# A change to a kernel

A Trainium2 kernel in raw Bass. Each change is traced through the code before it is run; then its result is given, and at the end why.

## The inputs

From the reference program:

~~~python
kernel_name = 'mk_decoder_preln_d4_seqx_r8_3357f6'
~~~

The reference program's inputs, by name, type and shape:

~~~text
x: float32 [8, 128, 128]
ctx_1024: float32 [8, 128, 128]
mask_BxSxS2_bf0: bool [8, 128, 128]
L0_attn_Wq: float32 [128, 1024]
L0_attn_Wkv: float32 [128, 64]
L0_attn_null_kv: float32 [64]
L0_attn_Wout: float32 [1024, 128]
L0_xattn_Wk: float32 [128, 128]
L0_xattn_bk: float32 [128]
L0_xattn_Wq: float32 [128, 128]
L0_xattn_bq: float32 [128]
L0_xattn_Wv: float32 [128, 128]
L0_xattn_bv: float32 [128]
L0_xattn_W1: float32 [128, 512]
L0_xattn_b1: float32 [512]
L0_xattn_W2: float32 [512, 128]
L0_xattn_b2: float32 [128]
L0_ffn_w_gate: float32 [512, 128]
L0_ffn_w_up: float32 [512, 128]
L0_ffn_w_down: float32 [128, 512]
L1_attn_in_proj_w: float32 [644, 128]
L1_attn_conv_w: float32 [384, 4]
L1_attn_conv_b: float32 [384]
L1_attn_init_states: float32 [4, 64, 64]
L1_attn_dt_bias: float32 [4]
L1_attn_A_log: float32 [4]
L1_attn_D: float32 [4]
L1_attn_norm_w: float32 [256]
L1_attn_out_proj_w: float32 [128, 256]
L1_xattn_wq_w: float32 [128, 128]
L1_xattn_wq_b: float32 [128]
L1_xattn_wk_w: float32 [128, 128]
L1_xattn_wk_b: float32 [128]
L1_xattn_wv_w: float32 [128, 128]
L1_xattn_wv_b: float32 [128]
L1_xattn_wo_w: float32 [128, 128]
L1_xattn_wo_b: float32 [128]
L1_ffn_router_scale: float32 [128]
L1_ffn_router_w: float32 [128, 8]
L1_ffn_gating_w: float32 [8, 2, 256, 128]
L1_ffn_linear_w: float32 [8, 256, 128]
L1_ffn_per_expert_scale: float32 [8]
L2_attn_Wq: float32 [128, 768]
L2_attn_Wk: float32 [128, 768]
L2_attn_Wv: float32 [128, 1536]
L2_attn_Wg: float32 [128, 1536]
L2_attn_Wo: float32 [1536, 128]
L2_attn_conv_q: float32 [768, 4]
L2_attn_conv_k: float32 [768, 4]
L2_attn_conv_v: float32 [1536, 4]
L2_attn_Wgk: float32 [128, 12]
L2_attn_Wb: float32 [128, 12]
L2_attn_b_b: float32 [12]
L2_attn_A_log: float32 [12]
L2_attn_dt_bias: float32 [12]
L2_attn_g_norm_weight: float32 [128]
L2_xattn_w_q: float32 [128, 128]
L2_xattn_b_q: float32 [128]
L2_xattn_w_k: float32 [128, 128]
L2_xattn_b_k: float32 [128]
L2_xattn_w_v: float32 [128, 128]
L2_xattn_b_v: float32 [128]
L2_xattn_w_o: float32 [128, 128]
L2_xattn_b_o: float32 [128]
L2_ffn_router_w: float32 [64, 128]
L2_ffn_correction_bias: float32 [64]
L2_ffn_up_w: float32 [64, 128, 64]
L2_ffn_down_w: float32 [64, 64, 128]
L2_ffn_shared_up_w: float32 [128, 256]
L2_ffn_shared_down_w: float32 [256, 128]
L3_attn_w_r: float32 [128, 128]
L3_attn_w_k: float32 [128, 128]
L3_attn_w_v: float32 [128, 128]
L3_attn_w_g: float32 [128, 128]
L3_attn_w_o: float32 [128, 128]
L3_attn_time_maa_k: float32 [128]
L3_attn_time_maa_v: float32 [128]
L3_attn_time_maa_r: float32 [128]
L3_attn_time_maa_g: float32 [128]
L3_attn_time_decay: float32 [16]
L3_attn_time_faaaa: float32 [16]
L3_attn_ln_g: float32 [128]
L3_attn_ln_b: float32 [128]
L3_xattn_Wq: float32 [128, 128]
L3_xattn_Wk: float32 [128, 128]
L3_xattn_Wv: float32 [128, 128]
L3_xattn_Wo: float32 [128, 128]
L3_ffn_W1: float32 [8, 128, 512]
L3_ffn_b1: float32 [8, 512]
L3_ffn_W2: float32 [8, 512, 128]
L3_ffn_b2: float32 [8, 128]
L3_ffn_Wr: float32 [128, 8]
L3_ffn_br: float32 [8]
~~~

## The kernel

This version passes the check below. Parts that the changes do not touch are left out, as marked.

~~~python
import numpy as np
import concourse.bass as bass
from concourse import mybir
F32 = mybir.dt.float32
BF16 = mybir.dt.bfloat16
U8 = mybir.dt.uint8
ALU = mybir.AluOpType
ACT = mybir.ActivationFunctionType
X = mybir.AxisListType.X
B, T, D = 8, 128, 128
H, HD = 16, 8
TOK = B * T
HALF = 512
# ... lines 14 to 34 left out
class Stage:
    def __init__(self, nc, name):
        self.nc, self.name = nc, name
        self.scope = nc.cleanup_on_exit()
    def __enter__(self):
        self.scope.__enter__()
        return self
    def __exit__(self, *exc):
        self.scope.__exit__(*exc)
    def sb(self, name, shape, dtype=F32):
        return self.nc.alloc_sbuf_tensor(f"{self.name}_{name}", shape, dtype)
    def sem(self, name):
        return self.nc.alloc_semaphore(f"{self.name}_{name}")
class Pack:
    def __init__(self, tile, places, loaded):
        self.tile, self.places, self.loaded = tile, places, loaded
# ... lines 51 to 62 left out
def layer_norm(nc, g, st, loads, awaited):
    norm = Norm(nc, g, st, name="first_")
    with nc.Block() as block:
        @block.sync
        def _(sp):
            start_loads(sp, loads, awaited)
        @block.vector
        def _(dve):
            for half in range(2):
                norm.take_moments(dve, half)
            for half in range(2):
                norm.scale(dve, half)
        @block.gpsimd
        def _(pool):
            for half in range(2):
                norm.invert(pool, half)
        @block.tensor
        def _(pe):
            for half in range(2):
                norm.turn(pe, half, g.bank[half])
        @block.scalar
        def _(act):
            for half in range(2):
                norm.keep(act, half, g.bank[half])
def start_loads(sp, loads, awaited):
    for pack, source in loads:
# ... lines 89 to 123 stand in the diff
                    nc.vector.tensor_copy(g.corner_bf[part, :], g.ident[part, part])
                nc.vector.tensor_copy(g.causal_bf[:, 0, :], g.const["neg_causal"])
                nc.vector.tensor_copy(g.shifted_bf[:, 0, :], g.const["neg_shifted"])
                nc.vector.tensor_reduce(g.in_group[:], g.const["head"].rearrange("p (i r) -> p r i", r=4), X, ALU.add)
            @block.gpsimd
            def _(pool):
                nc.gpsimd.memset(g.norm_scratch[4][:], -0.5)
class Norm:
    def __init__(self, nc, g, st, ahead=False, name="norm_"):
        self.nc, self.g = nc, g
        name = "ahead_" if ahead else name
        (self.var_ready, self.rstd_ready, self.h_ready, self.turned, self.hT_kept) = (
            st.sem(name + s) for s in ("var_ready", "rstd_ready", "h_ready", "turned", "hT_kept"))
# ... lines 137 to 145 left out
    def take_moments(self, dve, half, eps=1e-5):
# ... lines 147 to 172 left out
    def turn(self, pe, half, bank):
        if half < self.kept:
            return
        for j in range(4):
            if half >= self.scaled:
                pe.wait_ge(self.h_ready, 4 * (half - self.scaled) + j + 1)
            last = self.nc.tensor.transpose(bank[:, j * T:(j + 1) * T], self.g.h[:, 4 * half + j, :], self.g.ident)
        last.then_inc(self.turned, 1)
    def await_turned(self, engine, half):
        if half >= self.kept:
            engine.wait_ge(self.turned, half + 1 - self.kept)
    def keep(self, act, half, bank):
# ... lines 185 to 187 left out
        self.nc.scalar.activation(self.g.hT[:, half * HALF:(half + 1) * HALF], bank[:], ACT.Copy).then_inc(self.hT_kept, 1)
# ... lines 189 to 191 left out
def multi_query_attention(nc, g, w, st):
    NH, DH, Q = 16, 64, 4
    UNITS = B * NH // Q
    SCALE = DH ** -0.5
    W = T + 2
# ... lines 197 to 200 left out
    p, pT, oT = st.sb("p", [T, 4, Q, W]), st.sb("pT", [T, 3, Q * T]), st.sb("oT", [128, 4, 2 * T])
    (made, kept_act, kept_dve, null_ready, null_done, scored, shifted, exped, inverted, normed, turned, pT_kept_act,
     pT_kept_dve, mixed, oT_kept, projected, added) = (
        st.sem(s) for s in ("made", "kept_act", "kept_dve", "null_ready", "null_done", "scored", "shifted", "exped",
                            "inverted", "normed", "turned", "pT_kept_act", "pT_kept_dve", "mixed", "oT_kept",
                            "projected", "added"))
    bank = g.bank
    tps, oT_bank, out_bank = bank[6], bank[7][:, 0:2 * T], bank[7][:, 2 * T:3 * T]
    KV0, VAL0, KV1, VAL1 = 1, 7, 12, 21
    Q0 = (2, 4, 5, 6, 8, 9, 10, 11)
    Q1 = tuple(range(13, 21))
    BY_ACT = (0, 2, 3, 5, 8, 10, 13, 15, 17, 19)
    BY_DVE = (1, 4, 6, 7, 9, 11, 12, 14, 16, 18, 20, 21)
    MADE = tuple(i for i in range(22) if i not in (0, 3))
    def part(i):
        return bank[4 + i % 4]
    def await_kept(engine, i):
        if i in BY_ACT:
            engine.wait_ge(kept_act, BY_ACT.index(i) + 1)
        else:
            engine.wait_ge(kept_dve, BY_DVE.index(i) + 1)
    def await_pT(engine, m):
        engine.wait_ge(pT_kept_dve if m % 2 else pT_kept_act, m // 2 + 1)
    def queries(i):
        j, half = (Q0.index(i), 0) if i in Q0 else (Q1.index(i), 1)
        return qT[:, j, half * HALF:(half + 1) * HALF]
# ... lines 227 to 231 left out
    with nc.Block() as block:
        @block.sync
        def _(sp):
            start_loads(sp, st.loads, [])
        @block.gpsimd
        def _(pool):
            nc.gpsimd.memset(causal[:, T:W], 0.0)
            nc.gpsimd.tensor_copy(causal[:, 0:T], g.causal_bf[:, 0, :]).then_inc(null_ready, 1)
            pool.wait_ge(w.loaded, 16)
            nc.gpsimd.tensor_tensor(kvT[:, :, T], bc(w["null2"][:, 0], 1, B), bc(w["null2"][:, 1], 1, B), ALU.add)
            nc.gpsimd.tensor_tensor(kvT[:, :, T + 1], bc(w["null2"][:, 0], 1, B), bc(w["null2"][:, 1], 1, B), ALU.add)
            nc.gpsimd.tensor_tensor(null_wide[:], bc(w["null2"][:, 0], 1, T), bc(w["null2"][:, 1], 1, T),
                                    ALU.add).then_inc(null_ready, 1)
            norm.invert(pool, 0)
            norm.invert(pool, 1)
            for m in range(UNITS):
                pool.wait_ge(inverted, m + 1)
                nc.gpsimd.tensor_tensor(p[:, m % 4, :, 0:T], p[:, m % 4, :, 0:T], bc(inv[:, m % 4, :], 2, T),
                                        ALU.mult).then_inc(normed, 1)
                if m == 25:
                    ahead.invert(pool, 0)
        @block.tensor
        def _(pe):
            def make(i, lhsT, half):
                if i >= 4:
                    await_kept(pe, i - 4)
                nc.tensor.matmul(part(i)[:], lhsT, g.hT[:, half * HALF:(half + 1) * HALF], start=True, stop=True).then_inc(made, 1)
# ... lines 259 to 268 left out
            def scores(s):
# ... lines 270 to 280 left out
                if s >= 3:
                    pe.wait_ge(exped, s - 2)
# ... lines 283 to 292 left out
            def turn(m):
# ... lines 294 to 296 left out
                for i in range(Q):
                    last = nc.tensor.transpose(tps[:, i * T:(i + 1) * T], p[:, m % 4, i, 0:T], g.ident)
                last.then_inc(turned, 1)
            def mix(m):
                await_pT(pe, m)
                if m >= 1:
                    pe.wait_ge(oT_kept, m)
                if m >= 3:
                    pe.wait_ge(added, (m - 1) // 2)
                for a in range(2):
                    last = nc.tensor.matmul(oT_bank[64 * a:64 * a + 64, :], kv[:, m // 4, :],
                                            pT[:, m % 3, 2 * a * T:2 * (a + 1) * T], start=True, stop=True)
                last.then_inc(mixed, 1)
            def project(h):
                pe.wait_ge(oT_kept, min(2 * h + 3, UNITS))
                if h >= 1:
                    pe.wait_ge(added, h)
                for m in (2 * h, 2 * h + 1):
                    for j in range(2):
                        pair = 2 * (m % 4) + j
                        last = nc.tensor.matmul(out_bank, oT[:, m % 4, j * T:(j + 1) * T],
                                                w["wout"][:, pair * D:(pair + 1) * D],
                                                start=(m % 2 == 0 and j == 0), stop=(m % 2 == 1 and j == 1))
                last.then_inc(projected, 1)
            pe.wait_ge(w.loaded, 16)
            pe.wait_ge(null_ready, 2)
            for j in range(NH // 2):
# ... lines 324 to 339 left out
            scores(1)
            make_queries(Q0[7])
            make(KV1, w["wkv2"], 1)
            for i in Q1:
                make_queries(i)
            make_values(VAL1, 1)
            for s in range(2, UNITS + 6):
                if s % 2 == 1 and 0 <= s - 7:
                    project((s - 7) // 2)
                if s < UNITS:
                    scores(s)
                if 0 <= s - 4 < UNITS:
                    mix(s - 4)
                if s - 2 < UNITS:
                    turn(s - 2)
                if s == 32:
                    pe.wait_ge(exped, 30)
                    ahead.turn(pe, 0, bank[4])
        @block.scalar
        def _(act):
            def keep_hT(half):
                act.wait_ge(norm.turned, half + 1)
                nc.scalar.activation(g.hT[:, half * HALF:(half + 1) * HALF], part(3 * half)[:], ACT.Copy).then_inc(kept_act, 1)
            def keep_queries(i):
                act.wait_ge(made, MADE.index(i) + 1)
                nc.scalar.activation(queries(i), part(i)[:], ACT.Copy).then_inc(kept_act, 1)
            def weigh(s):
                act.wait_ge(shifted, s + 1)
                if s >= 4:
                    act.wait_ge(turned, s - 3)
# ... lines 370 to 376 left out
                last.then_inc(exped, 1)
            def keep_turned(m):
                act.wait_ge(turned, m + 1)
                if m >= 3:
                    act.wait_ge(mixed, m - 2)
                nc.scalar.activation(pT[:, m % 3, :], tps[:], ACT.Copy).then_inc(pT_kept_act, 1)
# ... lines 383 to 394 left out
            for s in range(2, UNITS + 2):
                if s < UNITS:
                    weigh(s)
                if s % 2 == 0:
                    keep_turned(s - 2)
                if s == 32:
                    ahead.keep(act, 0, bank[4])
        @block.vector
        def _(dve):
            def keep_keys(i, half):
                dve.wait_ge(made, MADE.index(i) + 1)
                nc.vector.tensor_copy(keys(half), rows_of(part(i)[:], 4)).then_inc(kept_dve, 1)
            def keep_queries(i):
# ... lines 408 to 418 left out
            def invert(m):
                dve.wait_ge(exped, m + 1)
                nc.vector.reciprocal(inv[:, m % 4, :], sums[:, m % 4, :]).then_inc(inverted, 1)
            def keep_turned(m):
                dve.wait_ge(turned, m + 1)
                if m >= 3:
                    dve.wait_ge(mixed, m - 2)
                nc.vector.tensor_copy(pT[:, m % 3, :], tps[:]).then_inc(pT_kept_dve, 1)
            def keep_mixed(m):
                dve.wait_ge(mixed, m + 1)
                if m >= 4:
                    dve.wait_ge(projected, (m - 4) // 2 + 1)
                nc.vector.tensor_copy(oT[:, m % 4, :], oT_bank).then_inc(oT_kept, 1)
# ... lines 432 to 437 stand in the diff
            norm.scale(dve, 1)
            keep_keys(KV0, 0)
            dve.wait_ge(null_done, 1)
# ... lines 441 to 457 left out
            for s in range(2, UNITS + 6):
                if s % 2 == 1 and 0 <= s - 7:
                    add((s - 7) // 2)
                if s % 2 == 0 and 0 <= s - 3 < UNITS:
                    keep_turned(s - 3)
                if s < UNITS:
                    find_shift(s)
                if 2 <= s - 1 < UNITS:
                    invert(s - 1)
                if 0 <= s - 4 < UNITS:
# ... lines 468 to 471 left out
                if s == 29:
                    dve.wait_ge(norm.turned, 2)
                    ahead.scale(dve, 0)
    g.norm_scaled, g.norm_kept = 1, 1
def small_head_attention(nc, g, w, st, scale, keys_from, shared_mask=None, per_sequence=False, out_weight=None):
# ... lines 477 to 479 left out
    FIRST = HALF // 2 if split else HALF
# ... lines 481 to 484 left out
    shift, kT, minus = st.sb("shift", [128, 4]), st.sb("kT", [128, HALF]), st.sb("minus", [128, 4, T])
    slots = values[:].rearrange("p b (j s) (t d) -> p (b j) (s t) d", s=2, d=HD)[:, :, 0::5, :]
    counters = values[:].rearrange("p b (j s) d -> p (b j) (s d)", s=2)[:, :, 2 * HD::4 * HD + 1]
    qT, oT = st.sb("qT", [128, TOK]), st.sb("oT", [128, TOK])
# ... lines 489 to 491 left out
    (cleared, shift_ready, minus_ready, places_ready, mask_ready, copies_ready, mask_made, mask_kept, q_made, q_kept, k_made, k_made_too, k_kept, k_kept_by_dve, k_kept_too,
     kT_kept, v_made, v_kept, biased, scored, topped, top_turned, topT_kept, flipped, exped, mixed, raw_kept, turned,
     normed, o_turned, oT_kept, projected, added) = (
        st.sem(s) for s in ("cleared", "shift_ready", "minus_ready", "places_ready", "mask_ready", "copies_ready", "mask_made", "mask_kept", "q_made",
# ... lines 496 to 498 left out
    bank = g.bank
# ... lines 500 to 509 left out
    turned_bank, out_bank = bank[4], bank[5][:, 0:D]
# ... lines 511 to 515 left out
    with nc.Block() as block:
        @block.sync
        def _(sp):
            start_loads(sp, st.loads, [])
        @block.gpsimd
        def _(pool):
# ... lines 522 to 529 left out
            pool.wait_ge(w.loaded, 16)
# ... lines 531 to 562 left out
        def _(pe):
# ... lines 564 to 595 left out
            def scores(n):
# ... lines 597 to 608 left out
                if n >= 4:
                    pe.wait_ge(oT_kept, n - 3)
# ... lines 611 to 631 left out
            def flip_scores(n):
# ... lines 633 to 638 left out
                if n >= 1:
                    pe.wait_ge(exped, G * n)
                if n >= 2:
                    pe.wait_ge(normed, n - 1)
                if n >= 4 and out_weight is not None:
                    pe.wait_ge(added, n - 3)
# ... lines 645 to 664 left out
            def mix_values(n):
                pe.wait_ge(exped, G * (n + 1))
# ... lines 667 to 675 left out
            def turn_out(n):
# ... lines 677 to 679 left out
                if n >= 1:
                    pe.wait_ge(oT_kept, n)
                nc.tensor.transpose(o_bank, o[:].rearrange("p m s d -> p (m s d)"), g.ident).then_inc(o_turned, 1)
            def turn_top(n):
                pe.wait_ge(topped, G * (n + 1))
                nc.tensor.transpose(top_bank, top[:], g.ident).then_inc(top_turned, 1)
            def project(n):
                pe.wait_ge(oT_kept, n + 1)
                if n + 3 < B:
                    pe.wait_ge(exped, G * (n + 3) + 2)
                if n >= 1:
                    pe.wait_ge(added, n)
                nc.tensor.matmul(out_bank, oT[:, n * T:(n + 1) * T], out_weight, start=True, stop=True).then_inc(projected, 1)
            def turn_mixed(n):
                pe.wait_ge(raw_kept, n + 1)
                if n + 1 < B:
                    pe.wait_ge(exped, G * (n + 1) + 1)
# ... lines 697 to 700 left out
                last.then_inc(turned, 1)
            pe.wait_ge(w.loaded, 16)
# ... lines 703 to 873 left out
def attention_with_mlp(nc, g, w, st):
    NJ = 4
    bank = g.bank
    oT, hid = small_head_attention(nc, g, w, st, 1.0, g.hT, shared_mask=g.shifted_bf[:, 0, :])
# ... lines 878 to 882 left out
        def _(pool):
            ahead.invert(pool, 0)
        @block.tensor
        def _(pe):
            for m in range(2 * NJ):
                j, half = m % NJ, m // NJ
                if m >= 6:
                    pe.wait_ge(kept, m - 5)
                if m == 5:
                    ternary.average(pe, bank[7])
                nc.tensor.matmul(bank[m % 6][:], w["w1"][:, j * 128:(j + 1) * 128],
                                 oT[:, half * HALF:(half + 1) * HALF], start=True, stop=True).then_inc(up, 1)
            for b in range(B):
                if b % 4 == 0:
                    pe.wait_ge(kept, NJ * (b // 4 + 1))
                if b == 4:
                    pe.wait_ge(ternary.unit_ready, 1)
                for j in range(NJ):
                    last = nc.tensor.matmul(bank[6 + b // 4][:, (b % 4) * D:(b % 4 + 1) * D],
                                            hid[:, j, b * T:(b + 1) * T], w["w2"][:, j * D:(j + 1) * D],
                                            start=(j == 0), stop=(j == NJ - 1))
                if b % 4 == 3:
                    last.then_inc(down, 1)
        @block.scalar
        def _(act):
            for m in range(2 * NJ):
                j, half = m % NJ, m // NJ
                act.wait_ge(up, m + 1)
                nc.scalar.activation(hid[:, j, half * HALF:(half + 1) * HALF], bank[m % 6][:], ACT.Gelu,
                                     bias=w["b1"][:, j:j + 1]).then_inc(kept, 1)
        @block.vector
        def _(dve):
            def add(half):
                b = slice(4 * half, 4 * half + 4)
                dve.wait_ge(down, half + 1)
                nc.vector.tensor_tensor(g.x[:, b, :], g.x[:, b, :], rows_of(bank[6 + half][:], 4), ALU.add)
            ternary.sum_rows(dve)
            nc.vector.tensor_tensor(g.x[:], g.x[:], bc(w["b2"], 1, B), ALU.add)
            ternary.round_weights(dve, bank[7])
            dve.drain()
            add(0)
            dve.drain()
            ahead.take_moments(dve, 0)
            add(1)
# ... lines 927 to 956 left out
class SoftmaxRouter:
    E = 8
    def __init__(self, nc, g, w, st):
        self.nc, self.g, self.w = nc, g, w
        E = self.E
# ... lines 962 to 964 left out
        self.made, self.centered, self.exped, self.routed, self.combine_turned, self.combT_kept, self.biases = (
            st.sem(s) for s in ("made", "centered", "exped", "routed", "combine_turned", "combT_kept", "biases"))
# ... lines 967 to 993 left out
        for half in range(2):
# ... lines 995 to 1020 left out
        for half in range(2):
            b = slice(4 * half, 4 * half + 4)
            self.nc.vector.tensor_tensor(self.g.x[:, b, :], self.g.x[:, b, :], rows_of(self.g.bank[6 + half][:], 4), ALU.add)
class RenormedRouter:
    E = 8
    def __init__(self, nc, g, w, st):
        self.nc, self.g, self.w = nc, g, w
        E = self.E
# ... lines 1029 to 1033 left out
        self.power_set, self.squared, self.rms_ready, self.router_ready, self.made, self.centered, self.exped = (
            st.sem(s) for s in ("power_set", "squared", "rms_ready", "router_ready", "made", "centered", "exped"))
# ... lines 1036 to 1090 left out
class GroupedRouter:
    E, G, SCALE = 64, 8, 2.5
    def __init__(self, nc, g, w, st):
        self.nc, self.g, self.w = nc, g, w
        E, G = self.E, self.G
# ... lines 1096 to 1180 left out
def many_experts(nc, g, w, st):
    SHARED, TILES, AHEAD, BATCH, RING = 2, 32, 20, 4, 3
    PER_HALF = SHARED + TILES
    UNITS = 2 * PER_HALF
    norm, route = Norm(nc, g, st), GroupedRouter(nc, g, w, st)
    bank = g.bank
# ... lines 1187 to 1190 left out
    shares = nc.dram_tensor("L2_ffn_shares", (route.E, 2, HALF), F32).ap()
    (hidden, relued, squared, weighed, summed, y_kept, y_turned, share_turned, share_kept, share_written) = (
        st.sem(s) for s in ("hidden", "relued", "squared", "weighed", "summed", "y_kept", "y_turned", "share_turned",
                            "share_kept", "share_written"))
# ... lines 1195 to 1197 left out
        half, j = k // PER_HALF, k % PER_HALF
        return half, j < SHARED, (TILES + j if j < SHARED else j - SHARED)
    def weighed_before(k):
        half, j = k // PER_HALF, k % PER_HALF
        return TILES * half + max(j - SHARED, 0)
    with nc.Block() as block:
        @block.sync
        def _(sp):
# ... lines 1206 to 1208 left out
            def load_shares(m):
# ... lines 1210 to 1212 left out
                source = shares[2 * BATCH * q:2 * BATCH * (q + 1), half, :].rearrange("(j e) t -> e j t", e=2)
# ... lines 1214 to 1226 left out
        def _(pool):
            norm.invert(pool, 0)
            norm.invert(pool, 1)
        @block.tensor
        def _(pe):
# ... lines 1232 to 1257 left out
            pe.wait_ge(w.loaded, 16)
# ... lines 1259 to 1281 left out
        def _(act):
# ... lines 1283 to 1290 left out
            def keep_shares(half):
                act.wait_ge(share_turned, half + 1)
                nc.scalar.activation(shareT[:, half, :], bank[6 + half][0:route.E, :], ACT.Copy).then_inc(share_kept, 1)
            def keep_outputs(half):
                act.wait_ge(summed, PER_HALF * (half + 1))
                act.wait_ge(share_written, 32)
                nc.scalar.activation(yT[:, half, :], out[half][:], ACT.Copy).then_inc(y_kept, 1)
# ... lines 1298 to 1313 left out
        def _(dve):
# ... lines 1315 to 1326 left out
            dve.wait_ge(w.loaded, 16)
# ... lines 1328 to 1349 left out
def gated_experts(nc, g, w, st):
    E, TILES = 8, 2
    norm, route = Norm(nc, g, st), RenormedRouter(nc, g, w, st)
    bank = g.bank
    act_out, aT = st.sb("act_out", [128, 2, TILES, HALF]), st.sb("aT", [128, 2, TILES, HALF])
    hidden, activated, gated, summed, added = (st.sem(s) for s in ("hidden", "activated", "gated", "summed", "added"))
    up, out = bank[0:4], bank[4:6]
    UNITS = 2 * E
    def unit(m):
        return m // E, m % E, m % 2
    with nc.Block() as block:
        @block.sync
        def _(sp):
            start_loads(sp, st.loads, [])
        @block.gpsimd
        def _(pool):
            norm.invert(pool, 0)
            norm.invert(pool, 1)
            route.gpsimd(pool)
        @block.tensor
        def _(pe):
# ... lines 1371 to 1379 left out
            def project_down(m):
                half, ex, u = unit(m)
                pe.wait_ge(gated, TILES * (m + 1))
                if m >= 2:
                    pe.wait_ge(added, m - 1)
# ... lines 1385 to 1390 left out
            pe.wait_ge(w.loaded, 16)
# ... lines 1392 to 1402 left out
        def _(act):
            norm.keep(act, 0, bank[6])
            for m in range(UNITS):
                half, ex, u = unit(m)
                if m == 1:
                    norm.keep(act, 1, out[0])
                if m == 2:
                    route.scalar(act)
                for j in range(TILES):
                    act.wait_ge(hidden, 2 * TILES * m + j + 1)
                    if m >= 2:
                        act.wait_ge(gated, TILES * (m - 2) + j + 1)
                    nc.scalar.activation(act_out[:, u, j, :], up[j][:], ACT.Gelu_apprx_tanh).then_inc(activated, 1)
        @block.vector
        def _(dve):
# ... lines 1418 to 1426 left out
            def weigh(m):
# ... lines 1428 to 1435 left out
                last.then_inc(added, 1)
# ... lines 1437 to 1447 left out
def wide_experts(nc, g, w, st):
    E, TILES = 8, 4
    norm, route = Norm(nc, g, st), SoftmaxRouter(nc, g, w, st)
    bank = g.bank
    rows, shift = g.bias_rows, st.sb("shift", [128, E * TILES])
    aT = st.sb("aT", [128, 2, TILES, HALF])
    rows_turned, shift_kept, hidden, activated, summed, added = (
        st.sem(s) for s in ("rows_turned", "shift_kept", "hidden", "activated", "summed", "added"))
    up, out = bank[0:4], bank[4:6]
    UNITS, LATE = 2 * E, 3
    def unit(m):
        return m // E, m % E, m % 2
    with nc.Block() as block:
        @block.gpsimd
        def _(pool):
            norm.invert(pool, 0)
            norm.invert(pool, 1)
        @block.tensor
        def _(pe):
# ... lines 1467 to 1474 left out
            def project_down(m):
                half, ex, u = unit(m)
                pe.wait_ge(activated, TILES * (m + 1))
                if m >= 2:
                    pe.wait_ge(added, m - 1)
# ... lines 1480 to 1485 left out
            pe.wait_ge(w.loaded, 16)
            pe.wait_ge(g.bias_loaded, 16)
            nc.tensor.transpose(bank[6][:, 0:E * TILES], rows, g.ident[0:E * TILES, 0:E * TILES]).then_inc(rows_turned, 1)
# ... lines 1489 to 1503 left out
        def _(act):
            act.wait_ge(rows_turned, 1)
            nc.scalar.activation(shift[:], bank[6][:, 0:E * TILES], ACT.Copy).then_inc(shift_kept, 1)
            act.wait_ge(shift_kept, 1)
            norm.keep(act, 0, out[0])
            norm.keep(act, 1, out[1])
            for m in range(UNITS):
                half, ex, u = unit(m)
                if m == 1:
                    route.scalar(act)
                if m >= 2:
                    act.wait_ge(summed, m - 1)
                for j in range(TILES):
                    act.wait_ge(hidden, TILES * m + j + 1)
                    nc.scalar.activation(aT[:, u, j, :], up[j][:], ACT.Gelu,
                                         bias=shift[:, TILES * ex + j:TILES * ex + j + 1]).then_inc(activated, 1)
                if m == LATE + 1:
                    route.keep_weights(act)
        @block.vector
        def _(dve):
            def weigh(m):
                half, ex, u = unit(m)
                dve.wait_ge(summed, m + 1)
                dve.drain()
                for b in range(4):
                    seq = 4 * half + b
                    last = nc.vector.scalar_tensor_tensor(g.x[:, seq, :], out[u][:, b * D:(b + 1) * D],
                                                          route.combine[:, seq, ex:ex + 1], g.x[:, seq, :],
                                                          ALU.mult, ALU.add)
                last.then_inc(added, 1)
            norm.take_moments(dve, 0)
            norm.take_moments(dve, 1)
            norm.scale(dve, 0)
            norm.scale(dve, 1)
            route.vector(dve)
            for m in range(UNITS):
                weigh(m)
                if m == LATE:
                    dve.drain()
                    route.add_biases(dve)
def ternary_ffn(nc, g, w, st):
    INNER, PAIRS = HALF, B // 2
    bank, wq, unit = g.bank, g.ternary_wq, g.ternary_unit
# ... lines 1547 to 1551 left out
    prodf, prodq = st.sb("prodf", [T, 2, INNER]), st.sb("prodq", [T, 2, INNER], BF16)
    peak2, inv2, out_scale = (st.sb(s, [T, B]) for s in ("peak2", "inv2", "out_scale"))
    prodT, table = st.sb("prodT", [128, 2, 4, T], BF16), st.sb("table", [T, 1])
# ... lines 1555 to 1560 stand in the diff
        def _(sp):
            start_loads(sp, st.loads, [])
        @block.gpsimd
        def _(pool):
            norm.invert(pool, 0)
            norm.invert(pool, 1)
            ahead.invert(pool, 0)
        @block.tensor
        def _(pe):
            def turn_rows(half):
                pe.wait_ge(quantised, half + 1)
                for j in range(4):
                    last = nc.tensor.transpose(tps[half][:, j * T:(j + 1) * T], hq[:, 4 * half + j, :], g.ident_bf[:])
# ... lines 1574 to 1585 left out
            def turn_products(q):
# ... lines 1587 to 1589 left out
                for u in range(2):
                    if q >= 1:
                        pe.wait_ge(prodT_kept, 2 * q + u - 1)
                    for j in range(4):
                        last = nc.tensor.transpose(tps[u][:, j * T:(j + 1) * T], prodq[:, u, j * 128:(j + 1) * 128], g.ident_bf[:])
                    last.then_inc(prod_turned, 1)
            def project(q):
                for u in range(2):
                    pe.wait_ge(prodT_kept, 2 * q + u + 1)
                    if q >= 1:
                        pe.wait_ge(added, 2 * q + u - 1)
                    for j in range(4):
# ... lines 1602 to 1607 stand in the diff
            make_hidden(1)
            for q in range(PAIRS):
                turn_products(q)
                if q + 2 < PAIRS:
                    make_hidden(q + 2)
                project(q)
        @block.scalar
        def _(act):
            def keep_rows(half):
                act.wait_ge(h_turned, half + 1)
                nc.scalar.activation(hqT[:, half * HALF:(half + 1) * HALF], tps[half][:, 0:HALF], ACT.Copy).then_inc(hqT_kept, 1)
# ... lines 1619 to 1625 left out
            def scale(q):
# ... lines 1627 to 1629 left out
                for u in range(2):
                    n = 2 * q + u
                    last = nc.scalar.activation(prodf[:, u, :], prod[:, q % 2, u, :], ACT.Copy, scale=inv2[:, n:n + 1])
                last.then_inc(scaled, 1)
            def keep_products(q):
                for u in range(2):
                    act.wait_ge(prod_turned, 2 * q + u + 1)
                    if q >= 1:
# ... lines 1638 to 1643 stand in the diff
            for q in range(PAIRS):
                scale(q)
                if q + 1 < PAIRS:
# ... lines 1647 to 1649 left out
        def _(dve):
# ... lines 1651 to 1687 left out
            def add(q):
                for n in (2 * q, 2 * q + 1):
                    dve.wait_ge(made, n + 1)
                    nc.vector.scalar_tensor_tensor(g.x[:, n, :], out[n % 2][:, 0:D], out_scale[:, n:n + 1], g.x[:, n, :],
                                                   ALU.mult, ALU.add).then_inc(added, 1)
# ... lines 1693 to 1714 left out
def time_mix(nc, g, w, st):
    bank = g.bank
# ... lines 1717 to 1735 left out
    (cleared, padded, weights_blended, rate_ready, decays, root_ready, consts_turned, consts_kept, group_sums, centering_ready,
     r_made, r_kept, k_made, k_kept, v_made, v_kept, g_made, g_kept, scored, decayed, mixed, y_kept, c_made, c_kept, var_made,
     var_ready, rstd_ready, rstd_turned, rstdT_kept, spread, scaled, gated, made, added) = (st.sem(x) for x in names)
# ... lines 1739 to 1747 left out
    with nc.Block() as block:
        @block.sync
        def _(sp):
            start_loads(sp, st.loads, [])
            for i in range(4):
                sp.dma_start(g.mask8[32 * i:32 * i + 32], g.dram["mask"].rearrange("b (c p) k -> p b c k", p=32)).then_inc(
                    g.mask_loaded, 16)
            bias_at = g.packs["L3_ffn"].places["b1"][0]
            sp.dma_start(g.bias_rows, g.dram["L3_ffn"][0:1, bias_at:bias_at + g.bias_rows.shape[0] * 128].rearrange(
                "o (a b) -> (o a) b", b=128)).then_inc(g.bias_loaded, 16)
        @block.gpsimd
        def _(pool):
# ... lines 1760 to 1766 left out
            pool.wait_ge(w.loaded, 16)
# ... lines 1768 to 1787 left out
        def _(pe):
            def turn_consts():
                nc.tensor.transpose(const_bank[:, 0:T], w["ln_g"], g.ident)
                nc.tensor.transpose(const_bank[:, T:2 * T], w["ln_b"], g.ident)
                nc.tensor.transpose(const_bank[0:H, 2 * T:3 * T], g.const["head"], g.ident).then_inc(consts_turned, 1)
# ... lines 1793 to 1854 left out
            def project(q):
                pe.wait_ge(gated, q + 1)
                for i in range(2):
                    last = nc.tensor.matmul(last_bank[q][:, PAIR + i * D:PAIR + (i + 1) * D], z[:, q % 2, i * T:(i + 1) * T], w["w_o"],
                                            start=True, stop=True)
                last.then_inc(made, 1)
            pe.wait_ge(w.loaded, 16)
# ... lines 1862 to 1913 left out
        def _(act):
# ... lines 1915 to 1917 left out
            def keep_hT(half):
                act.wait_ge(norm.turned, half + 1)
                nc.scalar.activation(hTp[:, 4 * half:4 * half + 4, 1:T + 1], rows_of(turn_bank[half][:], 4),
                                     ACT.Copy).then_inc(norm.hT_kept, 1)
# ... lines 1922 to 1926 left out
            def keep_k(half):
                act.wait_ge(k_made, half + 1)
                nc.scalar.activation(kT[:, cols(half)], k_bank[half][:], ACT.Copy).then_inc(k_kept, 1)
            def keep_values(half):
                act.wait_ge(cleared, half + 1)
                act.wait_ge(v_made, half + 1)
                nc.scalar.activation(slots[:, 4 * half:4 * half + 4].rearrange("p b j s d -> p (b j) s d"),
                                     v_bank[half][:].rearrange("p (m s d) -> p m s d", s=4, d=HD), ACT.Copy).then_inc(v_kept, 1)
# ... lines 1935 to 1937 left out
            def keep_y(q):
# ... lines 1939 to 1941 left out
                nc.scalar.activation(yT[:, q % 2, :], y_bank[:, 0:PAIR], ACT.Copy).then_inc(y_kept, 1)
# ... lines 1943 to 1949 left out
            def keep_rstdT(q):
# ... lines 1951 to 1953 left out
                nc.scalar.activation(rstdT[:, q % 2, :], small_bank[0:H, PAIR:2 * PAIR], ACT.Copy).then_inc(rstdT_kept, 1)
# ... lines 1955 to 1957 left out
            act.wait_ge(w.loaded, 16)
            nc.scalar.activation(rate[:, 0, :], w["decay"], ACT.Exp).then_inc(rate_ready, 1)
            act.wait_ge(rate_ready, 1)
            nc.scalar.activation(rate[:, 1, :], rate[:, 0, :], ACT.Copy, scale=-1.0).then_inc(rate_ready, 1)
            act.wait_ge(consts_turned, 1)
            nc.scalar.activation(ln_cols[:], const_bank[:, 0:2 * T:T], ACT.Copy)
            nc.scalar.activation(headT[:], const_bank[0:H, 2 * T:3 * T], ACT.Copy).then_inc(consts_kept, 1)
            act.wait_ge(rate_ready, 2)
            act.wait_ge(g.tables.loaded, 16)
# ... lines 1967 to 2089 left out
def state_space(nc, g, w, st):
    norm = Norm(nc, g, st)
    NH, DH, DS, TAPS = 4, 64, 64, 4
    DI = NH * DH
    bank = g.bank
# ... lines 2095 to 2101 left out
        st.sem(x) for x in ("proj", "raw_kept", "convolved", "z_made", "z_kept", "dt_made", "pads_set", "abs_ready",
                            "e_ready", "u_ready", "log_ready", "rate_ready"))
    with nc.Block() as block:
        @block.sync
        def _(sp):
            start_loads(sp, st.loads, st.awaited)
        @block.gpsimd
        def _(pool):
            norm.invert(pool, 0)
            norm.invert(pool, 1)
            nc.gpsimd.memset(raw[:, :, :, 0:TAPS - 1], 0.0).then_inc(pads_set, 1)
# ... lines 2113 to 2202 left out
    staged, exponents, prods, decay_ready, pairs, summed, y_made, rms_ready, y_ready, y_turned, yT_kept, made, added = (
        st.sem(x) for x in ("staged", "exponents", "prods", "decay_ready", "pairs", "summed", "y_made", "rms_ready", "y_ready",
                            "y_turned", "yT_kept", "made", "added"))
# ... lines 2206 to 2213 left out
        def _(pool):
            def step(i, r):
                if has_unit(i, r, 0, PER):
                    n, u = sequence(i, r)
                    pool.wait_ge(prods, done(n - 2))
                    nc.gpsimd.tensor_copy(xs[:, u, :, :], c[:, 0:2, n, :])
                    nc.gpsimd.tensor_copy(bcs[:, u, :, :], c[0:DS, 2:4, n, :])
                    nc.gpsimd.tensor_tensor(later[:, u, :, :], bc(g.tables["gt"], 1, NH), bc(a[:, n, :], 2, T),
                                            ALU.mult).then_inc(staged, 1)
                if has_unit(i, r, 2, PER):
                    n, u = sequence(i, r - 2)
                    pool.wait_ge(y_made, done(n))
                    nc.gpsimd.tensor_tensor(rstd[:, u:u + 1], meansq[:, u:u + 1], power[:], ALU.pow).then_inc(rms_ready, 1)
            nc.gpsimd.memset(power[:], -0.5)
            credit(pool, staged, rms_ready)
            pipeline(pool, step, PER, LAG)
# ... lines 2230 to 2272 left out
        def _(act):
            def step(i, r):
                if has_unit(i, r, 0, PER):
                    n, u = sequence(i, r)
                    act.wait_ge(exponents, done(n))
                    act.wait_ge(summed, done(n - 2))
                    nc.scalar.activation(decay[:, u, :, :], rows_of(seg[u][:], NH), ACT.Exp)
                    nc.scalar.activation(decay0[:, u, :], mixed[u][:, T + DI:T + DI + NH], ACT.Exp).then_inc(decay_ready, 1)
                if has_unit(i, r, 2, PER):
                    n, u = sequence(i, r - 2)
                    act.wait_ge(y_turned, done(n))
                    act.wait_ge(made, done(n - 2))
                    nc.scalar.activation(yT[:, u, :, :], rows_of(yps[:, 0:DI], 2), ACT.Copy).then_inc(yT_kept, 1)
            credit(act, decay_ready, yT_kept)
            pipeline(act, step, PER, LAG)
# ... lines 2288 to 2329 left out
def delta_rule(nc, g, w, st):
    norm, ahead = Norm(nc, g, st), Norm(nc, g, st, ahead=True)
    NH, DK, DV, TAPS, G, NB = 12, 64, 128, 4, 4, 32
# ... lines 2333 to 2335 left out
    bank, banks = g.bank, g.banks
# ... lines 2337 to 2382 left out
     var_ready, rstd_ready, gated, o_turned, yT_kept, out_made, added) = (st.sem(x) for x in names)
# ... lines 2384 to 2430 left out
    with nc.Block() as block:
        @block.sync
        def _(sp):
            start_loads(sp, st.loads, [])
# ... lines 2435 to 2487 left out
                last = nc.gpsimd.tensor_copy(pick[:, i, 2 * i:2 * i + 2], g.const["half"])
# ... lines 2489 to 2516 left out
        def _(pe):
            def project(M):
                hg, m = M // 8, M % 8
                if M == 0:
                    norm.await_kept(pe, 0)
                if hg == 0:
                    if m >= 3:
                        tile_read(pe, M - 3)
                elif m < 2:
                    pe.wait_ge(p_ready, B * hg)
                else:
                    tile_read(pe, M - 2)
                for half in range(2):
                    if M == 0 and half == 1:
                        norm.await_kept(pe, 1)
                    last = nc.tensor.matmul(bank[pair_at(M) + half], weights_of(M)[0], g.hT[:, half * HALF:(half + 1) * HALF],
                                            start=True, stop=True)
                last.then_inc(proj, 1)
# ... lines 2535 to 2764 left out
        def _(act):
# ... lines 2766 to 2861 left out
            act.wait_ge(w.loaded, 16)
# ... lines 2863 to 2936 left out
        def _(dve):
# ... lines 2938 to 3068 left out
            def add_outputs(k):
                n = k % B
                dve.wait_ge(out_made, k + 1)
                nc.vector.tensor_tensor(g.x[:, n, :], g.x[:, n, :], out_of(k)[:, 0:D], ALU.add).then_inc(added, 1)
# ... lines 3073 to 3092 left out
            dve.wait_ge(w.loaded, 16)
# ... lines 3094 to 3176 left out
def build(nc, dram, out, layouts, first=0, last=12):
    g = Net()
    g.dram = dram
    g.banks = nc.alloc_psum_tensor("banks", [128, 8, HALF], F32)
    g.bank = [g.banks[:, n, :] for n in range(8)]
    g.bank_bf = [t[:].bitcast(BF16) for t in g.bank]
    sb = nc.alloc_sbuf_tensor
    g.x, g.h = sb("x", [T, B, D], F32), sb("h", [T, B, D], F32)
    g.hT, g.ctxT = sb("hT", [D, TOK], F32), sb("ctxT", [D, TOK], F32)
# ... lines 3186 to 3191 stand in the diff
    x_loaded, stored = nc.alloc_semaphore("x_loaded"), nc.alloc_semaphore("stored")
    g.x_loaded = x_loaded
    g.norm_rooted, g.norm_scaled, g.norm_kept = 0, 0, 0
    g.ternary_wq, g.ternary_unit = sb("ternary_wq", [128, 3, HALF], BF16), sb("ternary_unit", [128, 3], F32)
    g.region_a = sb("region_a", [128, max(layouts[n][1] for n in ("L1_ffn", "L2_ffn"))], F32)
# ... lines 3197 to 3202 stand in the diff
    first_c, last_c = ("L1_attn", "L1_xattn"), ("L3_attn", "L3_xattn")
    g.region_c = sb("region_c", [128, sum(layouts[n][1] for n in first_c)], F32)
    def place(name):
        places, cols = layouts[name]
        if name in ("L1_ffn", "L2_ffn"):
            tile = g.region_a[:, 0:cols]
# ... lines 3209 to 3221 left out
        return Pack(tile, places, nc.alloc_semaphore(f"{name}_loaded"))
    g.const, g.tables = place("const"), place("tables")
    run = STAGES[first:last]
    packs = g.packs = {name: place(name) for name, _ in run}
    late = {"L1_attn": ["L2_attn"], "L2_xattn": ["L2_ffn", "L3_attn", "L3_xattn", "L3_ffn"]}
    late = {at: [n for n in names if n in packs] if at in packs else [] for at, names in late.items()}
    g.ident = g.const["ident"]
# ... lines 3229 to 3235 stand in the diff
            st.loads = [(packs[n], dram[n]) for n in late.get(name, [])]
            awaited = [g.tables] if name == tables_from else []
            st.awaited = awaited
            if stage not in NORM_INSIDE or (awaited and stage is delta_rule):
                layer_norm(nc, g, st, st.loads, awaited)
                if stage is delta_rule:
                    g.norm_scaled, g.norm_kept = 2, 2
            stage(nc, g, packs[name], st)
    with nc.Block() as block:
        @block.sync
        def _(sp):
            sp.dma_start(out.rearrange("b t d -> t b d"), g.x[:]).then_inc(stored, 16)
            sp.wait_ge(stored, 16)
def constants():
    r, c = np.arange(128)[:, None], np.arange(128)[None, :]
    f = np.float32
    return [
        ("ident", np.eye(128, dtype=f)),
# ... lines 3254 to 3361 left out
def program(nc, arrays, layouts, first=0, last=12):
    dram = {k: nc.dram_tensor(f"in_{k}", a.shape, mybir.dt.from_np(a.dtype), kind="ExternalInput").ap()
# ... lines 3364 to 3374 left out
~~~

## The check

Each version is built for the chip and then run in the instruction-level simulator with its race detector on. The run must end, and the outputs must be finite and agree with the reference within bounds. A version can fail by a data race, a semaphore race, a deadlock, NaN or inf, wrong values, a read of memory that it has not written, or a refusal by the build. The simulator fills memory that was never written with NaN and refuses most reads of bytes that still belong to an earlier tile.

## Change 1, to the kernel above

~~~diff
--- before.py
+++ after.py
@@ -89,35 +89,19 @@
         sp.dma_start(pack.tile, source).then_inc(pack.loaded, 16)
     for pack in awaited:
         sp.wait_ge(pack.loaded, 16)
-def turn_context(nc, g, loads):
-    with Stage(nc, "context") as st:
-        ctx = st.sb("ctx", [T, B, D])
-        loaded, turned = st.sem("loaded"), st.sem("turned")
-        with nc.Block() as block:
+def begin(nc, g, loads):
+    with nc.Block() as block:
             @block.sync
             def _(sp):
                 sp.dma_start(g.const.tile, g.dram["const"]).then_inc(g.const.loaded, 16)
                 sp.dma_start(g.x[:], g.dram["x"].rearrange("b t d -> t b d")).then_inc(g.x_loaded, 16)
-                sp.dma_start(ctx[:], g.dram["ctx_1024"].rearrange("b t d -> t b d")).then_inc(loaded, 16)
-                for pack, source in loads:
+                for i, (pack, source) in enumerate(loads):
                     sp.dma_start(pack.tile, source).then_inc(pack.loaded, 16)
-            @block.tensor
-            def _(pe):
-                pe.wait_ge(g.const.loaded, 16)
-                pe.wait_ge(loaded, 16)
-                for half in range(2):
-                    for j in range(4):
-                        last = nc.tensor.transpose(g.bank[half][:, j * T:(j + 1) * T], ctx[:, 4 * half + j, :], g.ident)
-                    last.then_inc(turned, 1)
-            @block.scalar
-            def _(act):
-                for half in range(2):
-                    act.wait_ge(turned, half + 1)
-                    nc.scalar.activation(g.ctxT[:, half * HALF:(half + 1) * HALF], g.bank[half][:], ACT.Copy)
+                    if i == 2:
+                        sp.dma_start(g.ctx, g.dram["ctx_1024"].rearrange("b t d -> t b d")).then_inc(g.ctx_loaded, 16)
             @block.vector
             def _(dve):
                 dve.wait_ge(g.const.loaded, 16)
-                dve.wait_ge(g.x_loaded, 16)
                 nc.vector.tensor_copy(g.ident_bf[:], g.ident)
                 for i in range(4):
                     part = slice(32 * i, 32 * i + 32)
@@ -432,6 +416,7 @@
             def add(h):
                 dve.wait_ge(projected, h + 1)
                 nc.vector.tensor_tensor(g.x[:, h // 2, :], g.x[:, h // 2, :], out_bank, ALU.add).then_inc(added, 1)
+            dve.wait_ge(g.x_loaded, 16)
             norm.take_moments(dve, 0)
             norm.take_moments(dve, 1)
             norm.scale(dve, 0)
@@ -1555,6 +1540,7 @@
     quantised, h_turned, hqT_kept, hidden, silu_ready, prod_ready, inverted, scaled, rounded, prod_turned, prodT_kept, made, added = (
         st.sem(s) for s in ("quantised", "h_turned", "hqT_kept", "hidden", "silu_ready", "prod_ready", "inverted", "scaled",
                             "rounded", "prod_turned", "prodT_kept", "made", "added"))
+    ctx_turned = st.sem("ctx_turned")
     gate, up, tps, out = bank[0:2], bank[2:4], g.bank_bf[4:6], bank[6:8]
     with nc.Block() as block:
         @block.sync
@@ -1602,6 +1588,11 @@
                         last = nc.tensor.matmul(out[u][:, 0:D], prodT[:, u, j, :], wq[:, 2, j * D:(j + 1) * D],
                                                 start=(j == 0), stop=(j == 3))
                     last.then_inc(made, 1)
+            pe.wait_ge(g.ctx_loaded, 16)
+            for half in range(2):
+                for j in range(4):
+                    last = nc.tensor.transpose(out[half][:, j * T:(j + 1) * T], g.ctx[:, 4 * half + j, :], g.ident)
+                last.then_inc(ctx_turned, 1)
             turn_rows(0)
             make_hidden(0)
             turn_rows(1)
@@ -1638,6 +1629,9 @@
                         act.wait_ge(made, 2 * q + u - 1)
                     nc.scalar.activation(prodT[:, u, :, :], rows_of(tps[u][:, 0:HALF], 4), ACT.Copy).then_inc(prodT_kept, 1)
             nc.scalar.activation(table[:], g.ident[:, 0:1], ACT.Silu)
+            for half in range(2):
+                act.wait_ge(ctx_turned, half + 1)
+                nc.scalar.activation(g.ctxT[:, half * HALF:(half + 1) * HALF], out[half][:], ACT.Copy)
             keep_rows(0)
             silu(0)
             keep_rows(1)
@@ -3186,6 +3180,7 @@
     g.ident_bf = sb("ident_bf", [T, T], BF16)
     g.causal_bf, g.shifted_bf = sb("causal_bf", [T, 1, T], BF16), sb("shifted_bf", [T, 1, T], BF16)
     g.in_group, g.corner_bf = sb("in_group", [128, 4], F32), sb("corner_bf", [128, 32], BF16)
+    g.ctx_loaded = nc.alloc_semaphore("ctx_loaded")
     g.mask_loaded, g.bias_loaded = nc.alloc_semaphore("mask_loaded"), nc.alloc_semaphore("bias_loaded")
     g.norm_scratch = [sb("norm_stats", [T, B, 6], F32), sb("norm_moments", [T, B, 2], F32)] + [
         sb(f"norm_{n}", [T, B], F32) for n in ("var", "rstd", "power")]
@@ -3197,6 +3192,7 @@
     first_b = ("L0_attn", "L0_xattn", "L0_ffn")
     g.mask8 = g.region_a[:, 6144:7168].bitcast(U8).rearrange("p (b c k) -> p b c k", b=B, c=4)
     g.bias_rows = g.region_a[0:32, 7168:7296]
+    g.ctx = g.region_a[:, 7168:8192].rearrange("p (b d) -> p b d", b=B)
     g.mask_parts = g.region_a[:, 0:2048].bitcast(BF16).rearrange("p (b c k) -> p b c k", b=B, c=4)
     g.region_b = sb("region_b", [128, max(sum(layouts[n][1] for n in first_b), layouts["L2_attn"][1],
                                           layouts["L3_ffn"][1])], F32)
@@ -3229,7 +3225,7 @@
     early = [name for name, _ in run if not any(name in names for names in late.values())]
     early.insert(3, "tables")
     packs["tables"] = g.tables
-    turn_context(nc, g, [(packs[n], dram[n]) for n in early])
+    begin(nc, g, [(packs[n], dram[n]) for n in early])
     tables_from = next((name for name, _ in run if name in [n for n, _ in STAGES[3:]]), None)
     for name, stage in run:
         with Stage(nc, name) as st:
~~~

### Trace

1. The diff, hunk by hunk.
- `turn_context` becomes `begin`. The stage tile `ctx`, its `loaded` and `turned` semaphores, the PE transposes into banks 0 and 1, the ACT copies to `g.ctxT` and the DVE wait on `g.x_loaded` all leave. A DMA into `g.ctx` with `g.ctx_loaded` is issued after load `i == 2`.
- `multi_query_attention`: DVE waits on `g.x_loaded` before `norm.take_moments(dve, 0)`.
- `ternary_ffn`: a semaphore `ctx_turned`. PE waits on `g.ctx_loaded` and transposes into `out = bank[6:8]`. ACT copies both banks to `g.ctxT`.
- `build`: allocates `g.ctx_loaded`, sets `g.ctx = g.region_a[:, 7168:8192]`, and calls `begin`.

2. Removed waits. The old block held PE waits on `g.const.loaded` and `loaded`, ACT waits on `turned`, and DVE waits on `g.const.loaded` and `g.x_loaded`. DVE keeps `dve.wait_ge(g.const.loaded, 16)` ahead of `tensor_copy(g.ident_bf[:], g.ident)`. Everything left in that block's DVE body reads only const data, and Pool's memset reads nothing loaded. The PE wait on const guarded only transposes that are gone from there. Later stages use `g.ident` on PE after this Block, and the const wait stands inside the Block on DVE as it did.

3. Does anything read `g.x` before the moved wait? The printed body of `begin` does not. In the attention, Pool touches `causal`, `kvT`, `null_wide`, the norm scratch, `p` and the tiles these are made from, not `g.x`. PE reads `g.h`, `g.hT`, weights, the identity tiles and the stage's own tiles, not `g.x`. ACT copies from PSUM. On DVE, `dve.wait_ge(g.x_loaded, 16)` comes directly ahead of `take_moments(dve, 0)`, and the accumulation `add(h)` follows it on the same queue. The semaphore gets one DMA increment of 16, so 16 means all landed. The STAGES list is left out; this attention uses weights and an `ahead` norm whose half 0 serves the next stage, and its `NH`-head unit loop matches a first stage. Were another stage first, its read of `g.x` would be unguarded, but the moved wait only makes sense here. Closed on that reading.

4. Place of the DMA. `early` drops the late names, so it begins `L0_attn, L0_xattn, L0_ffn`, then `tables` by `insert(3, ...)`. At `i == 2` the L0_ffn load has been issued and the context DMA follows. It runs once, since the full run has more than three early packs. `g.ctx_loaded` belongs to this DMA alone, so no other increment can meet its wait.

5. Bounds and overlap in `region_a`. Columns 7168 to 8191 are 1024 fp32, viewed as `[128, 8, 128]`, matching `"b t d -> t b d"` with T = 128. The width of `region_a` is the larger of L1_ffn and L2_ffn. The tensor name `L2_ffn_shares` makes `many_experts` L2_ffn: 34 tiles of 128 columns for each of two weight matrices give 2 × 34 × 128 = 8704 columns. That is an estimate from the tile loop, and it exceeds 8192.

6. Does the early L1_ffn load reach column 7168? The place is `tile = g.region_a[:, 0:cols]`, and this load is in flight beside the context DMA. L3_ffn is the wide stage (its `b1` rows feed `g.bias_rows`), and L2_ffn is `many_experts`. The first_b region holds L0_ffn, which fits `ternary_ffn` with 3 × 512 columns. That leaves `gated_experts` for L1_ffn. Its up side is 8 experts × 4 banks' worth of 128 columns = 4096, its down side 8 × 2 × 128 = 2048, together 6144. Router columns (8) and norm or scale vectors remain, with 1024 columns of slack. The layout table is left out, so the exact figure is not printed; no visible term fills the slack.

7. Other tenants of those columns. `g.bias_rows` covers 7168 to 7295 on 32 partitions and is written in `time_mix`. L2_ffn is loaded at L2_xattn. L2_ffn would overwrite an earlier bias load, so `time_mix` must come after L2_ffn. Both writes therefore come in stages after `ternary_ffn`, whose PE transposes are the last readers of `g.ctx`; these reads are followed by `ctx_turned`, ACT copies and the rest of that Block. `mask8` ends at 7168 and does not overlap.

8. Is `g.ctxT` read before its new writer? Its readers would be cross-attentions. Between the first attention and the ternary stage stands `attention_with_mlp`, which drives `ternary.average` and `ternary.round_weights` for the next stage. It passes `g.hT` as keys: `small_head_attention(nc, g, w, st, 1.0, g.hT, ...)`. So neither earlier stage needs the context, and L1 onward sees `ctxT` written.

9. The new PE work. `pe.wait_ge(g.ctx_loaded, 16)` guards all eight transposes. Each is fp32 in, fp32 out, 128 × 128; four fill a 2 KiB bank: 4 × 128 × 4 = 2048 bytes. Bank 6 then raises `ctx_turned` to 1, bank 7 to 2. The PE completes matmuls in program order, so an increment on `last` covers its four.

10. Could the preceding stage still be reading banks 6 and 7? `add(1)` there is in the previous stage's DVE work, and the transposes are in a later Block. Inside `ternary_ffn`, DVE reads `out` only in `add(q)`, after `dve.wait_ge(made, n + 1)`. Quantising lines are left out.

11. ACT side. For half 0 it waits `ctx_turned >= 1` and reads bank 6 while PE may be writing bank 7: different banks, no collision. For half 1 it waits 2. PE next goes to `turn_rows(0)` on bank 4.

12. Does `project(0)` overwrite bank 6 while ACT still reads it? PE waits `prodT_kept >= 1` for u = 0 and 2 for u = 1. Those increments come from `keep_products(0)`, behind both copies on the ACT queue, which the Trainium skill gives as strict FIFO. The copies' reads precede that increment. For q = 1 to 3, the `added` wait governs as earlier. The first matmul of each group has `start=(j == 0)`, so leftover transposed data is overwritten.

13. Deadlock? PE needs only the DMA before the transposes; ACT needs only those transposes before `keep_rows(0)`. DVE's `quantised` depends on norm work and Pool. No edge returns to PE's start. ACT's delay merely postpones `hqT_kept`.

14. PSUM banks 0 and 1 are no longer filled at the start. Would the attention read cells there that it never writes? The score lines are left out; nothing printed shows such a read.

15. Weighing. The riskiest new access is the DMA into `region_a[:, 7168:8192]` beside the early L1_ffn load; the 6144 weight columns against 7168 close it as far as printed lines reach. The PSUM reuse is closed by `pe.wait_ge(self...)`-style counts, precisely `pe.wait_ge(prodT_kept, 2 * q + u + 1)`. Correction to that phrase: the `prodT_kept` wait is the line meant. No fault was found, so the forecast is a pass, with left-out layouts as the remaining risk.

Verdict before the run: it passes the check (chance of passing: 84 in 100).

### Result

The version read memory that it had not written, or went out of bounds.

~~~text
RuntimeError: Attempt to read data for sbuf tensor ctxT (id: 9) accessed memory that's uninitialized
~~~

## Trying a fix

The message names `ctxT`: bytes of it were read while unwritten. Change 1 removed the copies ahead of every stage; the only printed writer left is the pair of ACT copies in `ternary_ffn`. They fill both halves, so the failing read comes earlier. `multi_query_attention` prints only `g.hT` sources. The reader is likely a cross-attention ahead of the ternary stage, likely L0_xattn; step 8 assumed that `attention_with_mlp` alone stands there, although the STAGES list is left out. The copies' placement in `ternary_ffn` set the fault off. A repair must write all of `g.ctxT` after `g.ctx_loaded` and before it is read; the try does this before the second stage. A separate Block after the first stage does so whichever stage comes second, without disturbing the attention's bank schedule, and keeps the late load.

~~~diff
--- before.py
+++ after.py
@@ -459,4 +459,20 @@
                     ahead.scale(dve, 0)
     g.norm_scaled, g.norm_kept = 1, 1
+def turn_context(nc, g):
+    with Stage(nc, "context") as st:
+        turned = st.sem("turned")
+        with nc.Block() as block:
+            @block.tensor
+            def _(pe):
+                pe.wait_ge(g.ctx_loaded, 16)
+                for half in range(2):
+                    for j in range(4):
+                        last = nc.tensor.transpose(g.bank[half][:, j * T:(j + 1) * T], g.ctx[:, 4 * half + j, :], g.ident)
+                    last.then_inc(turned, 1)
+            @block.scalar
+            def _(act):
+                for half in range(2):
+                    act.wait_ge(turned, half + 1)
+                    nc.scalar.activation(g.ctxT[:, half * HALF:(half + 1) * HALF], g.bank[half][:], ACT.Copy)
 def small_head_attention(nc, g, w, st, scale, keys_from, shared_mask=None, per_sequence=False, out_weight=None):
     LAST = B + 4
@@ -1541,5 +1557,4 @@
         st.sem(s) for s in ("quantised", "h_turned", "hqT_kept", "hidden", "silu_ready", "prod_ready", "inverted", "scaled",
                             "rounded", "prod_turned", "prodT_kept", "made", "added"))
-    ctx_turned = st.sem("ctx_turned")
     gate, up, tps, out = bank[0:2], bank[2:4], g.bank_bf[4:6], bank[6:8]
     with nc.Block() as block:
@@ -1589,9 +1604,4 @@
                                                 start=(j == 0), stop=(j == 3))
                     last.then_inc(made, 1)
-            pe.wait_ge(g.ctx_loaded, 16)
-            for half in range(2):
-                for j in range(4):
-                    last = nc.tensor.transpose(out[half][:, j * T:(j + 1) * T], g.ctx[:, 4 * half + j, :], g.ident)
-                last.then_inc(ctx_turned, 1)
             turn_rows(0)
             make_hidden(0)
@@ -1630,7 +1640,4 @@
                     nc.scalar.activation(prodT[:, u, :, :], rows_of(tps[u][:, 0:HALF], 4), ACT.Copy).then_inc(prodT_kept, 1)
             nc.scalar.activation(table[:], g.ident[:, 0:1], ACT.Silu)
-            for half in range(2):
-                act.wait_ge(ctx_turned, half + 1)
-                nc.scalar.activation(g.ctxT[:, half * HALF:(half + 1) * HALF], out[half][:], ACT.Copy)
             keep_rows(0)
             silu(0)
@@ -3238,4 +3245,6 @@
                     g.norm_scaled, g.norm_kept = 2, 2
             stage(nc, g, packs[name], st)
+        if name == run[0][0]:
+            turn_context(nc, g)
     with nc.Block() as block:
         @block.sync
~~~

Both halves of `g.ctxT` are written before the second stage starts. The new Block relies on the same Block boundary that ordered the old unsignalled ACT copies before later readers. Banks 0 and 1 should carry nothing there: the attention's normalised half already sits in `g.hT`. One semaphore and no SBUF space are added. The risks are a left-out layout reaching column 7168 of `region_a`, and a first stage that is not the multi-query attention. Chance of passing: 85 in 100.

The patched version passed the check.

The run confirms that the context copies now precede the read that failed; it was not on a chip, and it does not name the reader, so the try's `L0_xattn` stays a guess at left-out lines. "before the second stage" is not a must even if that guess holds: the copies have only to stand, ordered, before the reads of `g.ctxT`. "One semaphore" is added, but `ctx_turned` goes. The patch cures the fault; its separate Block gives up overlap of the transposes with a stage's work.

## Why change 1 failed

The rule comes from the stated check: memory may not be read before it is written, and a stage order fixed by `for name, stage in run:` lets no later stage supply an earlier one. Before the change `turn_context` ran ahead of that loop and so protected every reader.

A chip would be harmed too (not run): by the code's stage order the reader would take bytes that do not hold the context.

The trace in hindsight. Step 8 went wrong. It asked the right question, then closed it with "So neither earlier stage needs the context", from the one call `small_head_attention(nc, g, w, st, 1.0, g.hT, ...)`. That line shows only that this caller takes `g.hT` as its `keys_from`.

The printed code gave reason for doubt. Step 6 had placed `ternary_ffn` as `L0_ffn`, and `first_b = ("L0_attn", "L0_xattn", "L0_ffn")` lists a stage that looks like a cross-attention before that. If `attention_with_mlp` filled that slot, the stage named for the context would take its keys from `g.hT`. The parameter `keys_from` also suggests another caller with another source. Moving the copies into an FFN therefore called for proof that no earlier stage reads them.

Step 6's assignment of `ternary_ffn` to `L0_ffn` was a size inference, not a printed fact, and the run of the patched version does not settle it: the copies now follow the first stage wherever `ternary_ffn` stands. Step 15 built its forecast of a pass on step 8's conclusion, and the DMA that it called the riskiest access was not where the run failed.

To carry over. When a buffer's only producer is moved from before all stages into one stage, list every stage that runs before its new place and show that none reads the buffer; one caller that uses another source proves nothing about the rest.
